# A change to a kernel

A Trainium2 kernel in Tile. Each change is traced through the code before it is run; then its result is given, and at the end why.

## The inputs

From the reference program:

~~~python
kernel_name = 'mk_conv_attn_hybrid_d4_conv_nchw256_880e36'
~~~

The reference program's inputs, by name, type and shape:

~~~text
x: float32 [2, 256, 48, 48]
L0_conv_ln_g: float32 [256]
L0_conv_ln_b: float32 [256]
L0_conv_pos_scale: float32 [1]
L0_conv_in_proj_w: float32 [1024, 256]
L0_conv_out_proj_w: float32 [256, 512]
L0_conv_conv_w_f: float32 [512, 4]
L0_conv_conv_b_f: float32 [512]
L0_conv_xproj_w_f: float32 [48, 512]
L0_conv_dtproj_w_f: float32 [512, 16]
L0_conv_dtproj_b_f: float32 [512]
L0_conv_A_log_f: float32 [512, 16]
L0_conv_D_f: float32 [512]
L0_conv_conv_w_b: float32 [512, 4]
L0_conv_conv_b_b: float32 [512]
L0_conv_xproj_w_b: float32 [48, 512]
L0_conv_dtproj_w_b: float32 [512, 16]
L0_conv_dtproj_b_b: float32 [512]
L0_conv_A_log_b: float32 [512, 16]
L0_conv_D_b: float32 [512]
L1_conv_Wqkv: float32 [256, 768]
L1_conv_bqkv: float32 [768]
L1_conv_dw_w: float32 [256, 1, 3, 3]
L1_conv_dw_b: float32 [256]
L1_conv_Wproj: float32 [256, 256]
L1_conv_bproj: float32 [256]
L1_conv_bn1_g: float32 [256]
L1_conv_bn1_b: float32 [256]
L1_conv_bn1_m: float32 [256]
L1_conv_bn1_v: float32 [256]
L1_conv_alpha1: float32 [1]
L1_conv_Wfc1: float32 [256, 2048]
L1_conv_bfc1: float32 [2048]
L1_conv_Wfc2: float32 [2048, 256]
L1_conv_bfc2: float32 [256]
L1_conv_bn2_g: float32 [256]
L1_conv_bn2_b: float32 [256]
L1_conv_bn2_m: float32 [256]
L1_conv_bn2_v: float32 [256]
L1_conv_alpha2: float32 [1]
L2_attn_W_embed: float32 [3, 768, 256]
L2_attn_b_embed: float32 [3, 768]
L2_attn_W_out: float32 [256, 768]
L2_attn_b_out: float32 [256]
L2_ffn_W_gat: float32 [256, 16]
L2_ffn_att_src: float32 [4, 4]
L2_ffn_att_dst: float32 [4, 4]
L2_ffn_b_gat: float32 [16]
L2_ffn_ln_gamma: float32 [16]
L2_ffn_ln_beta: float32 [16]
L2_ffn_W1: float32 [4, 256, 512]
L2_ffn_b1: float32 [4, 512]
L2_ffn_W2: float32 [4, 512, 256]
L2_ffn_b2: float32 [4, 256]
L2_ffn_edge_index: int32 [2, 1048576]
L3_attn_q_weight: float32 [256, 256]
L3_ffn_gate_w: float32 [256, 8]
L3_ffn_gate_b: float32 [8]
L3_ffn_w1: float32 [8, 256, 1024]
L3_ffn_b1: float32 [8, 1024]
L3_ffn_w2: float32 [8, 1024, 256]
L3_ffn_b2: float32 [8, 256]
~~~

## The kernel

This version passes the check below. Parts that the changes do not touch are left out, as marked.

~~~python
from contextlib import ExitStack
from itertools import chain, islice
import numpy as np
import concourse.bass as bass
import concourse.tile as tile
from concourse import bass_isa, mybir
from concourse._compat import with_exitstack
from concourse.masks import make_identity
F32 = mybir.dt.float32
I32 = mybir.dt.int32
BF16 = mybir.dt.bfloat16
AF = mybir.ActivationFunctionType
ALU = mybir.AluOpType
AX = mybir.AxisListType
PSUM = bass.MemoryType.PSUM
DRAM = bass.MemoryType.DRAM
P = 128
NB, C, HH, WW = 2, 256, 48, 48
L = HH * WW
T = NB * L
NT = T // P
W = 384
NCH = L // W
_VEC = [
    ("pos_scale", 1), ("ln_g", 2), ("ln_b", 2),
    ("conv_w_f", 16), ("conv_b_f", 4), ("dt_b_f", 4), ("A_log_f", 64), ("D_f", 4),
    ("conv_w_b", 16), ("conv_b_b", 4), ("dt_b_b", 4), ("A_log_b", 64), ("D_b", 4),
    ("bq", 2), ("dw_w", 18), ("dw_b", 2), ("bproj", 2),
# ... lines 29 to 35 stand in the diff
    _VOFF[_n] = (_NV, _w)
    _NV += _w
class Env:
    def __init__(self, ctx, tc, p):
        nc = self.nc = tc.nc
        self.tc, self.p, self.n_pools = tc, p, 0
        const = ctx.enter_context(tc.tile_pool(name="const", bufs=1))
        self.const = const
        self.dram = ctx.enter_context(tc.tile_pool(name="dram", bufs=1, space=DRAM))
        self.vec = const.tile([P, _NV], F32, name="vec")
        nc.sync.dma_start(self.vec, p["vecs"])
        self.ident = const.tile([P, P], F32, name="ident")
        make_identity(nc, self.ident)
        self.mean_c = const.tile([P, P], F32, name="mean_c")
        nc.vector.memset(self.mean_c, 1.0 / C)
        self.eps = {}
        for e in (1e-5, 1e-6):
            t = const.tile([P, 1], F32, name=f"eps{len(self.eps)}")
            nc.vector.memset(t, e)
            self.eps[e] = t
        self.x1_d = [self.dram.tile([P, 2, L], F32, name=f"x1_d{b}") for b in range(NB)]
        self.gmat = const.tile([P, P], F32, name="gmat")
        with tc.tile_pool(name="envw", bufs=1) as wp:
            same_block(self, wp, self.gmat, 3, 1.0 / 8)
            self.hmask = const.tile([P, P], F32, name="hmask")
            same_block(self, wp, self.hmask, 5, 32**-0.5)
        self.gn = const.tile([P, NB, 2, 2], F32, name="gn")
        self.st = const.tile([P, NB, 2, NCH, 6], F32, name="st")
        self.qc_d = self.dram.tile([P, NCH, 2, W], F32, name="qc_d")
        self.gm_d = self.dram.tile([3, 2, P, 2 * C], F32, name="gm_d")
        self.ub = const.tile([P, 3, 2, 2], F32, name="ub")
# ... lines 67 to 69 left out
    def v(self, name, a=0, n=None):
        off, w = _VOFF[name]
        n = w - a if n is None else n
        return self.vec[:, off + a : off + a + n]
def bc(ap, shape, axis):
    return ap.unsqueeze(axis).to_broadcast(shape)
def layernorm(E, wp, ps, src, dst, eps):
    nc = E.nc
    w = src.shape[2]
# ... lines 79 to 81 left out
    mp = ps.tile([P, w], F32, tag="ln", name="ln_mean")
# ... lines 83 to 89 left out
    vp = ps.tile([P, w], F32, tag="ln", name="ln_var")
    nc.tensor.matmul(vp, lhsT=E.mean_c, rhs=half, start=True, stop=True)
    rs = wp.tile([P, w], F32, tag="ln_rs", name="ln_rs")
    nc.scalar.activation(rs, vp, AF.Sqrt, bias=E.eps[eps])
# ... lines 94 to 106 left out
def add_products(E, tmp, eng, xr, acc):
    nc = E.nc
    HN = W // 2
# ... lines 110 to 124 left out
def run(steps):
# ... lines 126 to 143 left out
    nc.scalar.activation(gr, gv, AF.Sqrt, bias=E.eps[1e-5])
# ... lines 145 to 151 left out
def layer0(ctx, E):
    nc, tc, p = E.nc, E.tc, E.p
    NS, DB, TB = 16, 4, 3
    TILES = NS * DB
    READY = 54
    D = DB * P
    NX = 3 * NS
    EXP_AHEAD, DB_AHEAD, LAG = 6, 2, 10
    big = ctx.enter_context(tc.tile_pool(name="l0big", bufs=1))
    dr = ctx.enter_context(tc.tile_pool(name="l0d", bufs=2, space=DRAM))
    wp = ctx.enter_context(tc.tile_pool(name="l0w", bufs=2))
    up = ctx.enter_context(tc.tile_pool(name="l0u", bufs=1))
    psd = ctx.enter_context(tc.tile_pool(name="l0ps_d", bufs=3, space=PSUM))
    ps = ctx.enter_context(tc.tile_pool(name="l0ps_s", bufs=1, space=PSUM))
# ... lines 166 to 171 left out
    for b in range(NB):
        xi_d.append(E.dram.tile([P, DB, L + 6], F32, name=f"xi_d{b}"))
        z_d.append(E.dram.tile([P, NCH, TB, D], F32, name=f"z_d{b}"))
        yf_d.append(E.dram.tile([P, NCH, TB, D], F32, name=f"yf_d{b}"))
# ... lines 176 to 206 left out
        nc.scalar.activation(rs, vp, AF.Sqrt, bias=E.eps[1e-5])
# ... lines 208 to 248 left out
    first = project_in(0, 0)
# ... lines 250 to 281 left out
    def prepare(b, s, step, c, got):
# ... lines 283 to 322 left out
        got.append(dict(b=b, s=s, step=step, c=c, fwd=fwd, xs=xs, y=y, bcd=bcd))
# ... lines 324 to 342 left out
        ln = up.tile([P, DB, W], F32, tag="ln", name="ln")
        nc.scalar.activation(u, ex, AF.Identity, bias=one)
# ... lines 345 to 391 left out
    def head_products():
        DT, D = 6, 768
        for h, m, z in [(h, m, z) for h in range(3) for m in range(2) for z in range(2)]:
# ... lines 395 to 410 left out
            if z == 0:
                part = up.tile([P, 2 * C], F32, tag="rs", name="part")
# ... lines 413 to 432 left out
                nc.vector.tensor_tensor(ub[:, 1:2], ub[:, 1:2], E.v("b_out", m, 1), ALU.add)
            yield 0.9
    N_HEADS = 12 * 6 + 2 + 6 * (1 + 3 * 3 + 2) + 6 * (1 + 4 + 2)
    def contexts():
        flat = w_in.rearrange("p k m -> p (k m)")
# ... lines 438 to 447 left out
        def normed(c):
            xn = up.tile([P, 2, W], F32, tag="pos", name="xn0")
            nc.sync.dma_start(xn, E.x1_d[0][:, :, c * W : (c + 1) * W])
            for k in range(2):
                nc.scalar.activation(
                    xn[:, k, :], xn[:, k, :], AF.Identity,
                    bias=off[:, k : k + 1], scale=E.gn[:, 0, 1, k : k + 1],
                )
            return xn
        for c in range(NCH):
            xn = normed(c)
            yield 0
            one_, two = (
                up.tile([P, 2, W], F32, tag=t, name="kv").rearrange("p k w -> p (k w)")
# ... lines 462 to 516 left out
    order = [
# ... lines 518 to 536 left out
    def scale_b(g, j):
        if g * DB < last:
# ... lines 539 to 541 left out
            to, at, b_n = dbt[g][:, j, :], pc["dtt"][:, j, :], pc["bt"][:, j, n : n + 1]
# ... lines 543 to 629 left out
    after = None
    for i in range(len(order)):
# ... lines 632 to 643 left out
        at = LAG + 1
# ... lines 645 to 647 left out
        if (b, s, step) == (1, "f", 1):
            ways[1].append([group_stats(E, up, lambda: hold(1)[:, 0:2], 0), 3, 0, 20, 0])
            at = 20
        if i == 0:
            ways[1].append([project_in(*pieces[0]), N_IN, -1, 19, 0])
            at = 20
# ... lines 654 to 700 left out
        after = project_out(b, c, pc["y"]) if s == "b" else None
    later.sort(key=lambda e: e[0])
# ... lines 703 to 710 left out
    col = wp.tile([P, P], I32, tag="sb_col", name="sb_col")
    nc.gpsimd.iota(col, pattern=[[1, P]], base=0, channel_multiplier=0)
# ... lines 713 to 715 left out
def normalize_piece(E, wp, ps, c, eps=1e-5):
# ... lines 717 to 723 left out
    wp = ctx.enter_context(tc.tile_pool(name="l1w", bufs=2))
# ... lines 725 to 748 left out
    ps = ctx.enter_context(tc.tile_pool(name="l1ps", bufs=3, space=PSUM))
# ... lines 750 to 760 left out
    def fetch(c):
        q = wp.tile([P, 2, W], F32, tag="q", name="q")
        nc.sync.dma_start(q, E.qc_d[:, c])
        for m in range(2):
            nc.gpsimd.tensor_copy(
                img[:, m, 1 + c * RW : 1 + (c + 1) * RW, 1 : WW + 1],
                q[:, m].rearrange("p (r w) -> p r w", w=WW),
            )
# ... lines 769 to 857 left out
                hid = wp.tile([P, FG, W], F32, tag="hid", name="hid", bufs=3)
# ... lines 859 to 914 left out
def layer2_attn(ctx, E):
# ... lines 916 to 927 left out
    wp = ctx.enter_context(tc.tile_pool(name="l2w", bufs=2))
    ps = ctx.enter_context(tc.tile_pool(name="l2ps", bufs=3, space=PSUM))
# ... lines 930 to 946 left out
    for b in range(NB):
# ... lines 948 to 955 left out
        for h in range(NH):
# ... lines 957 to 1002 left out
            for m in range(2):
                for g in range(2):
                    o = t0 + h * S + g * HW2
                    py = ps.tile([P, HW2], F32, tag="mm", name="py")
                    for k in range(2):
                        nc.tensor.matmul(
                            py, lhsT=gm[:, h, k, C + m * P : C + (m + 1) * P],
# ... lines 1010 to 1018 left out
class Edges:
# ... lines 1020 to 1022 left out
    def __init__(self, ctx, E):
        nc, tc, p = E.nc, E.tc, E.p
        self.EP = EP = p["g_edge_index"].shape[1] // P
        self.SB = EP // self.NL
        keep = ctx.enter_context(tc.tile_pool(name="gkept", bufs=1))
        self.slots = keep.tile([P, self.NL, self.SLOT], F32, name="slots")
        self.oth = keep.tile([P, self.NO], F32, name="oth")
        self.cnt = keep.tile([P, NT], F32, name="cnt")
        self.left = keep.tile([P, self.NL], F32, name="left")
        self.rounds = keep.tile([P, 1], I32, name="rounds")
        self.iota = keep.tile([P, P], I32, name="iota")
        self.lo_row = keep.tile([P, P], F32, name="lo_row")
        self.NR = EP + self.NL * self.SLOT
        self.keys_d = E.dram.tile([P, EP], F32, name="keys_d")
        self.rest_d = E.dram.tile([P, self.NR], F32, name="rest_d")
        nc.gpsimd.iota(self.iota, pattern=[[1, P]], base=0, channel_multiplier=0)
        nc.vector.tensor_copy(self.lo_row, self.iota)
    def sort_list(self, E, wp, j):
        nc, p = E.nc, E.p
        SB = self.SB
        js = slice(j * SB, (j + 1) * SB)
# ... lines 1044 to 1058 left out
        part = wp.tile([P, SB], F32, tag="part", name="part", bufs=2)
# ... lines 1060 to 1068 left out
    def sort_rest(self, E, wp):
# ... lines 1070 to 1073 left out
        some, more = extra[:, : NL * FIRST], extra[:, NL * FIRST :]
        for out, a, b in ((some, 0, FIRST), (more, FIRST, SLOT)):
            part = self.slots[:, :, a:b]
# ... lines 1077 to 1086 left out
        both = wp.tile([P, NL // 2], F32, tag="both", name="both")
# ... lines 1088 to 1095 left out
    def count_last(self, E):
# ... lines 1097 to 1100 left out
        with (
            tc.tile_pool(name="gcnt", bufs=1) as wp,
            tc.tile_pool(name="gcntps", bufs=1, space=PSUM) as ps,
        ):
# ... lines 1105 to 1107 left out
            ids = wp.tile([P, HI, GC], BF16, name="ids")
# ... lines 1109 to 1119 left out
            for g in range(n // GC):
                gs = slice(g * GC, (g + 1) * GC)
                ol = wp.tile([P, GC, LO], BF16, tag="ol16", name="ol16", bufs=2)
# ... lines 1123 to 1134 left out
def target_maxima(E, edges, t_src, taken, best):
    nc, tc = E.nc, E.tc
    H, F = 4, t_src.shape[1]
    EP = edges.EP
    QT = 1
    QW = QT * P
    with (
        tc.tile_pool(name="gmax", bufs=1) as wp,
        tc.tile_pool(name="gmaxps", bufs=2, space=PSUM) as ps,
    ):
# ... lines 1145 to 1147 left out
        with tc.For_i(0, n_taken, 1):
            top = wp.tile([P, H, QW], F32, tag="top", name="top")
            ids = wp.tile([P, QW], F32, tag="ids", name="ids")
            ids_i = wp.tile([P, QW], I32, tag="ids_i", name="ids_i")
            for q in range(NT // QT):
# ... lines 1153 to 1155 left out
                for part in range(2):
                    keys = wp.tile([P, EP // 2], F32, tag="keys", name="keys")
                    nc.sync.dma_start(keys, edges.keys_d[:, part * (EP // 2) : (part + 1) * (EP // 2)])
                    with tc.For_i(0, EP // 2, 1) as j:
                        key = wp.tile([P, 1], F32, tag="key", name="key")
# ... lines 1161 to 1166 left out
                        gs = wp.tile([P, F], F32, tag="gs", name="gs")
                        nc.gpsimd.indirect_dma_start(
                            out=gs, out_offset=None, in_=t_src[:, :],
                            in_offset=bass.IndirectOffsetOnAxis(ap=sidx, axis=0),
# ... lines 1171 to 1173 left out
                        low = wp.tile([P, QW], F32, tag="low", name="low")
# ... lines 1175 to 1181 left out
                for h in range(H):
                    for i in range(QT):
                        tp = ps.tile([P, P], F32, tag="tp", name="tp")
# ... lines 1185 to 1187 left out
def decode(nc, wp, bits, sidx, didx):
    nc.vector.tensor_scalar(sidx, bits, 13, 0x1FFF, ALU.logical_shift_right, ALU.bitwise_and)
    nc.vector.tensor_scalar(sidx, sidx, -1.0, float(T - 1), ALU.mult, ALU.add)
    none = wp.tile(list(bits.shape), F32, tag="none", name="none")
# ... lines 1192 to 1194 left out
def add_edges(E, pools, keys, t_src, t_dst, lo_row, hi_row, fp, beside=None):
    nc = E.nc
    H, X, F, HI = 4, 4, 20, NT
    GQ = 8
# ... lines 1199 to 1212 left out
    for q in range(n // GQ):
        gs = cp.tile([P, GQ, F], F32, tag="gs", name="gs")
        gd = cp.tile([P, GQ, 2 * H], F32, tag="gd", name="gd")
        for j in range(GQ):
            o = q * GQ + j
            nc.gpsimd.indirect_dma_start(
                out=gs[:, j, :], out_offset=None, in_=t_src[:, :],
                in_offset=bass.IndirectOffsetOnAxis(ap=sidx[:, o : o + 1], axis=0),
            )
            nc.gpsimd.indirect_dma_start(
                out=gd[:, j, :], out_offset=None, in_=t_dst[:, :],
                in_offset=bass.IndirectOffsetOnAxis(ap=didx[:, o : o + 1], axis=0),
# ... lines 1225 to 1228 left out
    for q, (gs, gd) in enumerate(got):
# ... lines 1230 to 1244 left out
        for j in range(GQ):
            o = q * GQ + j
            ol = cp.tile([P, P], F32, tag="ol", name="ol", bufs=4)
# ... lines 1248 to 1258 left out
def graph_scores(E, xn, g, edges, beside, n_beside):
    nc, tc, p = E.nc, E.tc, E.p
    H, X, F, HI = 4, 4, 20, NT
    DUMMY = T
    with ExitStack() as ctx:
        keep = ctx.enter_context(tc.tile_pool(name="gkeep", bufs=1))
# ... lines 1265 to 1270 left out
        with tc.tile_pool(name="gnode", bufs=1) as wp:
# ... lines 1272 to 1281 left out
            with tc.tile_pool(name="gnps", bufs=2, space=PSUM) as ps:
# ... lines 1283 to 1315 left out
            far = wp.tile([P, NT, H], F32, name="far")
# ... lines 1317 to 1349 left out
            none = wp.tile([1, 2 * H], F32, name="none")
# ... lines 1351 to 1372 left out
        with (
            tc.tile_pool(name="goi", bufs=1) as ip,
            tc.tile_pool(name="goc", bufs=8) as cp,
            tc.tile_pool(name="gops", bufs=1, space=PSUM) as ps,
# ... lines 1377 to 1383 left out
        with (
            tc.tile_pool(name="gloop", bufs=1) as ip,
            tc.tile_pool(name="gcol", bufs=2) as cp,
            tc.tile_pool(name="gps", bufs=1, space=PSUM) as ps,
        ):
            with tc.For_i(0, n_rounds, 1):
                k8 = ip.tile([P, NP * 8], F32, tag="k8", name="k8")
                for j in range(NP):
                    part = ip.tile([P, 1024], F32, tag="rest", name="rest", bufs=2)
# ... lines 1393 to 1400 left out
        with tc.tile_pool(name="gsc", bufs=1) as wp:
# ... lines 1402 to 1405 left out
            full = [P, NT, H * X]
# ... lines 1407 to 1432 left out
            rank = wp.tile([P, NT, X], F32, name="rank")
# ... lines 1434 to 1451 left out
def layer2_ffn(ctx, E, edges):
    nc, tc, p = E.nc, E.tc, E.p
    NX, FT = 4, 4
    FQ, HN = FT // 2, W // 2
    AHEAD, BESIDE, EARLY = 2, 6, 8
    big = ctx.enter_context(tc.tile_pool(name="l2fbig", bufs=1))
    xn = E.xn
    w1 = big.tile([P, NX, 2, 512], F32, name="w1")
    w2 = big.tile([P, NX, FT, C], F32, name="w2")
# ... lines 1461 to 1466 left out
    ps = ctx.enter_context(tc.tile_pool(name="l2fps", bufs=1, space=PSUM))
    with (
        tc.tile_pool(name="l2fln", bufs=2) as lw,
        tc.tile_pool(name="l2fpl", bufs=2, space=PSUM) as psl,
# ... lines 1471 to 1486 left out
    def up(e, right, hid):
# ... lines 1488 to 1526 left out
    def down(c, e, hid):
# ... lines 1528 to 1539 left out
    def pieces(a, b):
        before = iter(())
        for c in range(a, b):
            right = right_x(c, wp)
            for e in range(NX):
                hid = wp.tile([P, FQ, 2, 2, HN], F32, tag="hid", name="hid")
# ... lines 1546 to 1549 left out
                before = down(c, e, hid)
# ... lines 1551 to 1554 left out
        tc.tile_pool(name="l2fw", bufs=2) as wp,
        tc.tile_pool(name="l2ft", bufs=1) as tmp,
        tc.tile_pool(name="l2fpo", bufs=1, space=PSUM) as pso,
    ):
        graph_scores(E, xn, g, edges, (pieces(0, AHEAD), pieces(AHEAD, BESIDE)), n_beside)
        with (
            tc.tile_pool(name="l2fgt", bufs=2) as wg,
            tc.tile_pool(name="l2fpg", bufs=2, space=PSUM) as psg,
        ):
            for c in range(T // W):
                tp = psg.tile([NX, W], F32, tag="gp", name="tp")
# ... lines 1566 to 1571 left out
    late = ctx.enter_context(tc.tile_pool(name="l2flate", bufs=2))
    wp, tmp = late, ctx.enter_context(tc.tile_pool(name="l2flt", bufs=1))
# ... lines 1574 to 1580 left out
    b2 = late.tile([NX, 3, P], F32, tag="b2", name="b2", bufs=1)
# ... lines 1582 to 1587 left out
    def join(c):
        gb = spread(c)
        xr = E.xres[:, :, c * W : (c + 1) * W]
        for e in range(NX):
            ye = late.tile([P, 2, W], F32, tag="ye", name="ye", bufs=3)
# ... lines 1593 to 1597 left out
    def values(c, e, hid, gb):
# ... lines 1599 to 1614 left out
        nc.vector.tensor_tensor(scaled, scaled, bc(gb[:, e], [P, FT, W], 1), ALU.mult)
        b11, b12, b21, b22 = (hid[:, :, r, h] for r in range(2) for h in range(2))
# ... lines 1617 to 1619 left out
        for q in range(FQ):
            for o, s in enumerate((1, 6, 2, 3, 4, 5, 7)):
# ... lines 1622 to 1629 left out
    items = [(c, e) for c in range(EARLY, T // W) for e in range(NX)]
    waiting, norms, joined = [], iter(()), 0
    joins = chain.from_iterable(join(c) for c in range(EARLY))
    for d in range(len(items) + 2):
        if d < len(items):
# ... lines 1635 to 1637 left out
            hid = late.tile([P, FQ, 2, 2, HN], F32, tag="hid", name="hid", bufs=3)
            steps = up(e, right, hid)
            waiting.append((c, e, hid, gb))
# ... lines 1641 to 1644 left out
        for k, _ in enumerate(steps):
            for _ in range((1, 1, 4, 4, 0, 4, 2)[k]):
                next(beside, None)
            if k % 3 == 2:
                next(joins, None)
            if k > 1 and k % 2 == 0:
                next(norms, None)
        run(beside)
        if d % 2 == 1 and joined < EARLY:
            norms = chain(norms, normalize_piece(E, tmp, psn, joined))
            joined += 1
        if now and now[1] == NX - 1:
            norms = chain(norms, normalize_piece(E, tmp, psn, now[0]))
    run(joins)
# ... lines 1659 to 1664 stand in the diff
        self.NJ = NJ = self.NX * self.JT
        NX = self.NX
        self.wp = wp
        self.xt_d = E.dram.tile([T, C], F32, name="xt_d")
        self.out_row = keep.tile([JP, NJ], I32, name="out_row")
        self.token = keep.tile([JP, NJ], I32, name="token")
        self.share_s = keep.tile([JP, NJ], F32, name="share_s")
        self.tg = wp.tile([P, 2, P + NX], F32, name="tg")
        nc.sync.dma_start(self.tg[:, :, P:], p["m_gate_w"].rearrange("(k p) e -> p k e", p=P))
        nc.vector.tensor_copy(self.tg[:, :, :P], bc(E.ident, [P, 2, P], 1))
        self.lg = wp.tile([P, NT, NX], F32, name="lg")
        self.gsum = wp.tile([P, NX], F32, name="gsum")
        self.both = wp.tile([P, NX], F32, name="both")
        self.gb = wp.tile([P, NX], F32, name="gb")
        nc.sync.dma_start(self.gb, p["m_gate_b"].partition_broadcast(P))
        ids_i = wp.tile([P, P], I32, name="ids_i")
        nc.gpsimd.iota(ids_i, pattern=[[1, P]], base=0, channel_multiplier=0)
        self.ids = wp.tile([P, P], F32, name="ids")
        nc.vector.tensor_copy(self.ids, ids_i)
        part_i = wp.tile([P, 1], I32, name="part_i")
        nc.gpsimd.iota(part_i, pattern=[[0, 1]], base=0, channel_multiplier=1)
        part = wp.tile([P, 1], F32, name="part")
        nc.vector.tensor_copy(part, part_i)
        self.firsts = wp.tile([P, self.JT - 1], F32, name="firsts")
        nc.vector.tensor_scalar(self.firsts, self.ids[:, 1 : self.JT], float(JP), None, ALU.mult)
        self.upto = wp.tile([P, P], F32, name="upto")
        nc.vector.tensor_scalar(self.upto, self.ids, part, None, ALU.is_ge)
        self.ones = wp.tile([P, P], F32, name="ones")
        nc.vector.memset(self.ones, 1.0)
        tid_i = wp.tile([P, NT], I32, name="tid_i")
        nc.gpsimd.iota(tid_i, pattern=[[P, NT]], base=1, channel_multiplier=1)
        self.tid = wp.tile([P, NT], F32, name="tid")
# ... lines 1697 to 1703 stand in the diff
        gp = ps.tile([P, self.NX], F32, tag="ln", name="gp")
        nc.tensor.matmul(gp, lhsT=self.ones, rhs=self.both, start=True, stop=True)
        nc.vector.tensor_copy(self.gsum, gp)
    def take(self, E, c, lw, psl):
        nc = E.nc
        TG, NX = self.TG, self.NX
        xtok = lw.tile([P, TG, C], F32, tag="gate_x", name="gate_x")
        raw = lw.tile([P, TG, NX], F32, tag="gate_raw", name="gate_raw")
        st = lw.tile([P, TG, 6], F32, tag="gate_st", name="gate_st")
        mv = lw.tile([P, TG, 2], F32, tag="gate_mv", name="gate_mv")
        for i in range(TG):
            o = slice(c * W + i * P, c * W + (i + 1) * P)
            xp = psl.tile([P, 2, P + NX], F32, tag="ln", name="xp")
            for k in range(2):
                nc.tensor.matmul(
                    xp[:, k, :], lhsT=E.xres[:, k, o], rhs=self.tg[:, k, :], start=True, stop=True
                )
            nc.scalar.copy(xtok[:, i, :].rearrange("p (k m) -> p k m", k=2), xp[:, :, :P])
            nc.vector.tensor_copy(raw[:, i], xp[:, 0, P:])
            nc.vector.tensor_tensor(raw[:, i], raw[:, i], xp[:, 1, P:], ALU.add)
# ... lines 1724 to 1727 left out
        nc.scalar.activation(rs, mv[:, :, 1], AF.Sqrt, bias=E.eps[1e-5])
        nc.vector.reciprocal(rs, rs)
        full = [P, TG, NX]
        lg = self.lg[:, c * TG : (c + 1) * TG]
        nc.vector.tensor_tensor(lg, bc(mv[:, :, 0], full, 2), bc(self.gsum, full, 1), ALU.mult)
        nc.vector.tensor_tensor(lg, raw, lg, ALU.subtract)
        nc.vector.tensor_tensor(lg, lg, bc(rs, full, 2), ALU.mult)
        nc.vector.tensor_tensor(lg, lg, bc(self.gb, full, 1), ALU.add)
# ... lines 1736 to 1744 left out
    def place(self, E, a, b, ps):
        nc = E.nc
        NX, CAP, JT, JP, NJ = self.NX, self.CAP, self.JT, self.JP, self.NJ
        ids, ones = self.ids, self.ones
        n = b - a
        bs = slice(a, b)
        full = [P, n, NX]
        class wp:
            @staticmethod
            def tile(shape, dtype, name, tag=None, bufs=None):
                if shape[1] != n:
                    return self.wp.tile(shape, dtype, tag=tag, name=name, bufs=bufs)
                most = [shape[0], NT // NB] + list(shape[2:])
                return self.wp.tile(most, dtype, tag=tag, name=name)[:, :n]
        pb = wp.tile(full, F32, tag="pb", name="pb")
        red = wp.tile([P, n], F32, tag="red", name="red")
        nc.vector.tensor_reduce(red, self.lg[:, bs], AX.X, ALU.max)
        nc.vector.tensor_tensor(pb, self.lg[:, bs], bc(red, full, 2), ALU.subtract)
        nc.scalar.activation(pb, pb, AF.Exp)
        oh = wp.tile(full, F32, tag="oh", name="oh")
        nc.vector.tensor_scalar(oh, pb, 1.0, float(NX), ALU.is_lt, ALU.mult)
        nc.vector.tensor_tensor(oh, oh, bc(ids[:, :NX], full, 1), ALU.add)
        idx = wp.tile([P, n], F32, tag="idx", name="idx")
        nc.vector.tensor_reduce(idx, oh, AX.X, ALU.min)
        nc.vector.tensor_tensor(oh, bc(ids[:, :NX], full, 1), bc(idx, full, 2), ALU.is_equal)
        both = ps.tile([P, 2, NT // NB, NX], F32, tag="ln", name="both")
        pp, tp = both[:, 0, :n], both[:, 1, :n]
        nc.tensor.matmul(pp, lhsT=self.upto, rhs=oh, start=True, stop=False, skip_group_check=True)
        nc.tensor.matmul(tp, lhsT=ones, rhs=oh, start=False, stop=True, skip_group_check=True)
        run = wp.tile(full, F32, tag="run", name="run")
        if n > self.TG:
            tot = wp.tile(full, F32, tag="tot", name="tot")
            nc.vector.tensor_copy(tot, tp)
            for e in range(NX):
                nc.vector.tensor_tensor_scan(
                    run[:, :, e], ones[:, :n], tot[:, :, e], self.before[:, e : e + 1],
                    ALU.mult, ALU.add,
                )
            if b < NT:
                nc.vector.tensor_copy(self.before, run[:, n - 1, :])
            nc.vector.tensor_tensor(run, run, tot, ALU.subtract)
        else:
# ... lines 1787 to 1794 stand in the diff
        nc.vector.tensor_tensor(run, run, pp, ALU.add)
        nc.vector.tensor_tensor(run, run, oh, ALU.mult)
        pos = wp.tile([P, n], F32, tag="pos", name="pos")
        nc.vector.tensor_reduce(pos, run, AX.X, ALU.add)
        nc.vector.tensor_scalar(pos, pos, -1.0, None, ALU.add)
        hi = wp.tile([P, n], F32, tag="hi", name="hi")
        part = wp.tile([P, n, JT - 1], F32, tag="part", name="part")
        nc.vector.tensor_tensor(
            part, bc(self.firsts, [P, n, JT - 1], 1), bc(pos, [P, n, JT - 1], 2), ALU.is_le
        )
        nc.vector.tensor_reduce(hi, part, AX.X, ALU.add)
        lo = wp.tile([P, n], F32, tag="lo", name="lo")
        nc.vector.scalar_tensor_tensor(lo, hi, float(-JP), pos, ALU.mult, ALU.add)
        nc.vector.scalar_tensor_tensor(hi, idx, float(JT), hi, ALU.mult, ALU.add)
        over = wp.tile([P, n], F32, tag="over", name="over")
        nc.vector.tensor_scalar(over, pos, float(CAP), float(NX * CAP), ALU.is_ge, ALU.mult)
        nc.vector.tensor_tensor(hi, hi, over, ALU.add)
        rhs = wp.tile([P, n, 2, NJ], F32, tag="rhs", name="rhs")
        table = [P, n, NJ]
        nc.vector.tensor_tensor(
            rhs[:, :, 0, :], bc(ids[:, :NJ], table, 1), bc(hi, table, 2), ALU.is_equal
        )
        nc.vector.tensor_tensor(rhs[:, :, 1, :], rhs[:, :, 0, :], bc(share, table, 2), ALU.mult)
# ... lines 1818 to 1840 stand in the diff
    MT = L // P
    MQ, HN = MT // 2, W // 2
    xn = E.xn
    with (
        tc.tile_pool(name="l3big", bufs=1) as big,
        tc.tile_pool(name="l3w", bufs=2) as wp,
        tc.tile_pool(name="l3t", bufs=1) as tmp,
        tc.tile_pool(name="l3lw", bufs=2) as lw,
        tc.tile_pool(name="l3ps", bufs=1, space=PSUM) as ps,
        tc.tile_pool(name="l3po", bufs=1, space=PSUM) as pso,
    ):
# ... lines 1852 to 1855 left out
        class ln1:
            @staticmethod
            def tile(shape, dtype, tag, name):
                pool, own = {"ln_half": (tmp, "p1"), "ln_sq": (wp, "tv"), "ln_rs": (tmp, "u2")}[tag]
                return pool.tile(shape, dtype, tag=own, name=name)
        n = NT // NB
        gate.sums(E, psl)
        behind = normalize_piece(E, ln1, psl, T // W - 1)
# ... lines 1864 to 1879 left out
        def by_token(b, xtok):
            for i in range(MQ):
                tp = ps.tile([P, 2, 2, P], F32, tag="yv"[i % 2], name="tp")
# ... lines 1883 to 1904 left out
        def scores(pair, out):
            at = wp.tile([P, 4, 2, HN], F32, tag="at", name="at", bufs=3)
# ... lines 1907 to 1939 left out
        def values(q, h, at, tv):
# ... lines 1941 to 1952 left out
            if i:
                next(behind, None)
            if i == MQ - 1:
                xr = E.xres[:, :, b * L + c * W : b * L + (c + 1) * W]
                add_products(E, tmp, nc.vector if (b, c) == (NB - 1, NCH - 1) else nc.gpsimd, xr, acc)
                run(behind)
                behind = gate.take(E, b * NCH + c, lw, psl)
                if c == NCH - 1 and b < NB - 1:
                    behind = chain(behind, gate.place(E, b * n, (b + 1) * n, psl))
                elif c == NCH - 3 and b == NB - 1:
                    behind = chain(behind, gate.place(E, b * n, NT - 2 * gate.TG, psl))
                elif c == NCH - 2 and b == NB - 1:
                    behind = chain(behind, gate.place(E, NT - 2 * gate.TG, NT - gate.TG, psl))
# ... lines 1966 to 1968 left out
        for d in range(0, len(quads) + 4, 2):
            pair = quads[d : d + 2]
            if pair and pair[0][1:] == (0, 0):
                b = pair[0][0]
                x = xn[:, :, b * L : (b + 1) * L].rearrange("p k (i h q) -> p k i h q", h=2, q=P)
                run(queries(b, 0))
# ... lines 1975 to 1983 left out
            for k, _ in enumerate(scores(pair, waiting) if pair else range(1)):
                for _ in range((0, 0, 4, 4, 0, 4, 2)[k] if pair else 14):
                    next(beside, None)
                if k in (1, 4):
                    next(side, None)
            run(beside)
            if pair and (d == 0 or d == len(quads) // 2 + 2):
                tokens[pair[0][0]] = xtok = big.tile([P, MQ, 2, 2, P], F32, tag="xtok", name="xtok")
                run(by_token(pair[0][0], xtok))
        run(behind)
# ... lines 1994 to 2021 stand in the diff
    ):
# ... lines 2023 to 2115 stand in the diff
        tc.tile_pool(name="l3yps", bufs=3, space=PSUM) as ps,
    ):
        for c in range(NT // TG):
            yt = wp.tile([P, TG, C], F32, tag="yt", name="yt")
            nc.sync.dma_start(
                yt, y_tok[c * W : (c + 1) * W, :].rearrange("(i p) d -> p i d", p=P)
            )
            for k in range(2):
                yp = ps.tile([P, W], F32, tag="yp", name="yp")
                for i in range(TG):
                    nc.tensor.transpose(
                        yp[:, i * P : (i + 1) * P], yt[:, i, k * P : (k + 1) * P], E.ident
# ... lines 2128 to 2139 left out
def hybrid_kernel(ctx: ExitStack, tc: tile.TileContext, p: dict):
    E = Env(ctx, tc, p)
    layer0(E)
    with tc.tile_pool(name="resid", bufs=1) as held, tc.tile_pool(name="norm", bufs=1) as pool:
        E.xres = held.tile([P, 2, T], F32, name="xres")
        load_x(E, 1, 0)
        E.xn = pool.tile([P, 2, T], F32, name="xn")
        with ExitStack() as kept:
# ... lines 2148 to 2155 left out
def _pos_table():
    import numpy as np
    f = np.float32
    inv = f(1.0) / np.power(f(10000.0), np.arange(0, C, 2, dtype=f) / f(C))
    s = inv.astype(f)[:, None] * np.arange(L, dtype=f)[None, :]
    return np.concatenate([np.sin(s), np.cos(s)], axis=0).astype(f)
def lay_out(i):
    import numpy as np
    def cols(a):
        a = np.asarray(a).reshape(-1, P, *np.asarray(a).shape[1:])
        return np.moveaxis(a, 1, 0).reshape(P, -1)
    def one(a):
        return np.broadcast_to(np.asarray(a).reshape(1, 1), (P, 1))
    l0, l1 = "L0_conv_", "L1_conv_"
    v = {
        "pos_scale": one(i[l0 + "pos_scale"]), "ln_g": cols(i[l0 + "ln_g"]), "ln_b": cols(i[l0 + "ln_b"]),
        "bq": cols(np.asarray(i[l1 + "bqkv"])[:C]), "dw_w": cols(np.asarray(i[l1 + "dw_w"]).reshape(C, 9)),
# ... lines 2173 to 2179 stand in the diff
            v[f"{n}_{s}"] = cols(i[f"{l0}{src}_{s}"])
    for n in ("dw_b", "bproj", "bn1_g", "bn1_b", "bn1_m", "bn1_v", "bfc1", "bfc2", "bn2_g", "bn2_b", "bn2_m", "bn2_v"):
        v[n] = cols(i[l1 + n])
    a = {"vecs": np.concatenate([v[n] for n, _ in _VEC], axis=1)}
    a["x"] = np.asarray(i["x"]).reshape(NB, C, L)
    a["pos"] = _pos_table()
    a["in_proj_wT"] = np.asarray(i[l0 + "in_proj_w"]).T
    a["out_proj_wT"] = np.asarray(i[l0 + "out_proj_w"]).T
    for s in "fb":
        a[f"xproj_wT_{s}"] = np.asarray(i[f"{l0}xproj_w_{s}"]).T
        a[f"dtproj_wT_{s}"] = np.asarray(i[f"{l0}dtproj_w_{s}"]).T
    for n in ("Wqkv", "bqkv", "Wproj", "Wfc1", "Wfc2"):
        a[n] = np.asarray(i[l1 + n])
    a["W_embed"] = np.asarray(i["L2_attn_W_embed"])
    a["W_outT"] = np.asarray(i["L2_attn_W_out"]).T
# ... lines 2195 to 2202 stand in the diff
    from concourse.bass_utils import run_bass_kernel_spmd
    nc = bacc.Bacc("TRN2", target_bir_lowering=False, num_devices=1)
    arrays = {f"in_{k}": a for k, a in lay_out(inputs).items()}
    p = {
        k[3:]: nc.dram_tensor(k, a.shape, mybir.dt.from_np(a.dtype), kind="ExternalInput").ap()
        for k, a in arrays.items()
    }
    p["out"] = nc.dram_tensor("out_0", (NB, C, L), F32, kind="ExternalOutput").ap()
# ... lines 2211 to 2213 left out
    return r.results[0]["out_0"].reshape(NB, C, HH, WW)
~~~

## The check

Each version is built for the chip and then run in the instruction-level simulator with its race detector on. The run must end, and the outputs must be finite and agree with the reference within bounds. A version can fail by a data race, a semaphore race, a deadlock, NaN or inf, wrong values, a read of memory that it has not written, or a refusal by the build. The simulator fills memory that was never written with NaN and refuses most reads of bytes that still belong to an earlier tile. Tile gives a tile its slot at its first write; tiles of one tag take their slots in the order in which the code first writes them, while other ready work may be reordered; a deadlock over slots is found when the kernel is built. The race detector takes semaphore waits and drains, with what follows from them, as order. Queue order serves between TensorE's matmuls and transposes, except in the row-tile case below; on another engine it does not order a compute instruction's write after an earlier compute instruction's read, whatever the distance. It also counts as data races, when nothing orders them, two engines on one PSUM bank and 32-partition quadrant, reads included; two matmuls from different row tiles of one tiling mode into one bank and quadrant; and two Pool instructions in which different Q7 cores both read or both write the same 16 partitions, the cores being counted from each operand's start partition. A wait on an engine's compute instruction covers its earlier compute instructions. Most reads of SBUF or PSUM bytes last written under another tensor's name are refused, padding included.

## Change 1, to the kernel above

~~~diff
--- before.py
+++ after.py
@@ -29,7 +29,7 @@
     ("bn1_g", 2), ("bn1_b", 2), ("bn1_m", 2), ("bn1_v", 2), ("alpha1", 1),
     ("bfc1", 16), ("bfc2", 2),
     ("bn2_g", 2), ("bn2_b", 2), ("bn2_m", 2), ("bn2_v", 2), ("alpha2", 1),
-    ("b_embed", 18), ("b_out", 2), ("e_b1", 16), ("e_b2", 8), ("m_b1", 64),
+    ("b_embed", 18), ("b_out", 2), ("e_b1", 16), ("e_b2", 8),
 ]
 _VOFF, _NV = {}, 0
 for _n, _w in _VEC:
@@ -1659,6 +1659,7 @@
     run(norms)
 class Gate:
     NX, CAP, JT, TG = 8, 720, 6, 3
+    TJ = 3
     def __init__(self, E, keep, wp):
         nc, p = E.nc, E.p
         self.JP = JP = self.CAP // self.JT
@@ -1697,7 +1698,67 @@
         nc.vector.tensor_copy(self.tid, tid_i)
         self.before = wp.tile([P, NX], F32, name="before")
         nc.vector.memset(self.before, 0.0)
-        self.table = wp.tile([JP, 2, NJ], F32, name="table")
+        self.table = wp.tile([2 * NJ, JP], F32, name="table")
+        self.orders(E, keep, part)
+    def orders(self, E, keep, part):
+        nc, wp = E.nc, self.wp
+        NJ, TJ = self.NJ, self.TJ
+        self.NS = NS = NJ // TJ
+        N2 = 2 * NJ
+        self.expert = keep.tile([P, NS], I32, name="expert")
+        self.n_tiles = keep.tile([P, 1], I32, name="n_tiles")
+        second = wp.tile([P, 1], F32, name="second")
+        nc.vector.tensor_scalar(second, part, float(NJ), None, ALU.is_ge)
+        col = wp.tile([P, 1], F32, name="col")
+        nc.vector.scalar_tensor_tensor(col, second, float(-NJ), part, ALU.mult, ALU.add)
+        self.first = wp.tile([P, NS], F32, name="first")
+        nc.vector.tensor_scalar(self.first, self.ids[:, :NS], float(TJ), None, ALU.mult)
+        self.offset = wp.tile([P, 1], F32, name="offset")
+        past = wp.tile([P, NS], F32, name="past")
+        nc.vector.tensor_scalar(past, self.first, -1.0, col, ALU.mult, ALU.add)
+        self.mine = wp.tile([P, NS], F32, name="mine")
+        nc.vector.tensor_scalar(self.mine, past, 0.0, None, ALU.is_ge)
+        low = wp.tile([P, NS], F32, name="low")
+        nc.vector.tensor_scalar(low, past, float(TJ), None, ALU.is_lt)
+        nc.vector.tensor_tensor(self.mine, self.mine, low, ALU.mult)
+        nc.vector.tensor_tensor(past, past, self.mine, ALU.mult)
+        nc.vector.tensor_reduce(self.offset, past, AX.X, ALU.add)
+        self.target = wp.tile([P, 2, NJ], F32, name="target")
+        far = wp.tile([P, 2], F32, name="far")
+        nc.vector.tensor_scalar(far[:, 0:1], second, -9999.0, None, ALU.mult)
+        nc.vector.tensor_scalar(far[:, 1:2], second, 9999.0, -9999.0, ALU.mult, ALU.add)
+        nc.vector.tensor_tensor(
+            self.target, bc(self.ids[:, :NJ], [P, 2, NJ], 1), bc(far, [P, 2, NJ], 2), ALU.add
+        )
+        self.which = wp.tile([P, self.NX, NS // self.NX], F32, name="which")
+        nc.vector.tensor_copy(self.which, bc(self.ids[:, : self.NX], list(self.which.shape), 2))
+    def order(self, E, ps):
+        nc, wp = E.nc, self.wp
+        NX, NJ, NS, TJ, JP = self.NX, self.NJ, self.NS, self.TJ, self.JP
+        on = wp.tile([P, NX, NS // NX], F32, name="on")
+        for g in range(NS // NX):
+            nc.vector.tensor_scalar(on[:, :, g], self.before, float(g * TJ * JP), None, ALU.is_gt)
+        flat = on.rearrange("p e g -> p (e g)")
+        rank = wp.tile([P, NS], F32, name="rank")
+        nc.vector.tensor_tensor_scan(rank, self.ones[:, :NS], flat, 0.0, ALU.mult, ALU.add)
+        nc.vector.tensor_copy(self.n_tiles, rank[:, NS - 1 :])
+        nc.vector.tensor_scalar(rank, rank, float(TJ), 997.0, ALU.mult, ALU.add)
+        nc.vector.tensor_tensor(rank, rank, flat, ALU.mult)
+        nc.vector.tensor_scalar(rank, rank, -1000.0, None, ALU.add)
+        full = [P, NS, NS]
+        is_at = wp.tile(full, F32, name="is_at")
+        nc.vector.tensor_tensor(is_at, bc(rank, full, 1), bc(self.first, full, 2), ALU.is_equal)
+        nc.vector.tensor_tensor(
+            is_at, is_at, bc(self.which.rearrange("p e g -> p (e g)"), full, 1), ALU.mult
+        )
+        nc.vector.tensor_reduce(self.expert, is_at, AX.X, ALU.add)
+        at = wp.tile([P, 1], F32, name="at")
+        nc.vector.tensor_tensor(rank, rank, self.mine, ALU.mult)
+        nc.vector.tensor_reduce(at, rank, AX.X, ALU.add)
+        nc.vector.tensor_tensor(at, at, self.offset, ALU.add)
+        move = wp.tile([P, 2, NJ], F32, name="move")
+        nc.vector.tensor_scalar(move, self.target, at, None, ALU.is_equal)
+        return move
     def sums(self, E, ps):
         nc = E.nc
         nc.vector.tensor_tensor(self.both, self.tg[:, 0, P:], self.tg[:, 1, P:], ALU.add)
@@ -1787,8 +1848,9 @@
             nc.vector.tensor_copy(run[:, 0, :], self.before)
             for i in range(n - 1):
                 nc.vector.tensor_tensor(run[:, i + 1, :], run[:, i, :], tp[:, i, :], ALU.add)
-            if b < NT:
-                nc.vector.tensor_tensor(self.before, run[:, n - 1, :], tp[:, n - 1, :], ALU.add)
+            nc.vector.tensor_tensor(self.before, run[:, n - 1, :], tp[:, n - 1, :], ALU.add)
+        if b == NT:
+            move = self.order(E, ps)
         share = wp.tile([P, n], F32, tag="share", name="share")
         nc.vector.tensor_reduce(share, pb, AX.X, ALU.add)
         nc.vector.reciprocal(share, share)
@@ -1818,23 +1880,30 @@
         nc.vector.tensor_tensor(
             rhs[:, :, 0, :], rhs[:, :, 0, :], bc(self.tid[:, bs], table, 2), ALU.mult
         )
-        tb = ps.tile([JP, 2, NJ], F32, tag="ln", name="tb")
+        tb = ps.tile([2 * NJ, JP], F32, tag="ln", name="tb")
         for i in range(n):
             ol = wp.tile([P, JP], F32, tag="ol", name="ol", bufs=3)
             nc.vector.tensor_scalar(ol, ids[:, :JP], lo[:, i : i + 1], None, ALU.is_equal)
-            nc.tensor.matmul(tb, lhsT=ol, rhs=rhs[:, i], start=i == 0, stop=i == n - 1)
+            nc.tensor.matmul(
+                tb, lhsT=rhs[:, i].rearrange("p a j -> p (a j)"), rhs=ol, start=i == 0, stop=i == n - 1
+            )
         if a == 0:
             nc.vector.tensor_copy(self.table, tb)
         else:
             nc.vector.tensor_tensor(self.table, self.table, tb, ALU.add)
         if b == NT:
-            nc.vector.tensor_scalar(self.token, self.table[:, 0, :], -1.0, 0.0, ALU.add, ALU.max)
-            nc.vector.tensor_copy(self.share_s, self.table[:, 1, :])
+            both = ps.tile([JP, 2, NJ], F32, tag="ln", name="moved")
+            nc.tensor.matmul(
+                both.rearrange("p a j -> p (a j)"), lhsT=self.table,
+                rhs=move[: 2 * NJ].rearrange("p a j -> p (a j)"), start=True, stop=True,
+            )
+            nc.vector.tensor_scalar(self.token, both[:, 0, :], -1.0, 0.0, ALU.add, ALU.max)
             none = self.wp.tile([JP, NJ], F32, tag="none", name="none")
-            nc.vector.tensor_scalar(none, self.table[:, 0, :], 0.0, float(T + 1), ALU.is_equal, ALU.mult)
+            nc.vector.tensor_scalar(none, both[:, 0, :], 0.0, float(T + 1), ALU.is_equal, ALU.mult)
             nc.vector.scalar_tensor_tensor(
-                self.out_row, self.table[:, 0, :], -1.0, none, ALU.add, ALU.add
-            )
+                self.out_row, both[:, 0, :], -1.0, none, ALU.add, ALU.add
+            )
+            nc.vector.tensor_copy(self.share_s, both[:, 1, :])
         yield
 def layer3_attn(E, gate, psl):
     nc, tc, p = E.nc, E.tc, E.p
@@ -1994,28 +2063,16 @@
 @with_exitstack
 def layer3(ctx, E):
     nc, tc, p = E.nc, E.tc, E.p
-    NX, FT, CAP, JT = Gate.NX, 8, Gate.CAP, Gate.JT
-    JP = CAP // JT
-    HC = CAP // 2
+    FT, TJ = 8, Gate.TJ
+    JP = Gate.CAP // Gate.JT
+    TS = TJ * JP
     FMAX = 3.4028234663852886e38
     keep = ctx.enter_context(tc.tile_pool(name="l3keep", bufs=1))
-    wt1 = [ctx.enter_context(tc.tile_pool(name="l3wt", bufs=1))]
     y_tok = E.dram.tile([T + 1, C], F32, name="y_tok")
     zero = keep.tile([P, C], F32, name="zero")
     nc.gpsimd.memset(zero, 0.0)
     for i in range(NT):
         nc.sync.dma_start(y_tok[i * P : (i + 1) * P, :], zero)
-    def weights1(e):
-        w1 = wt1[e % 2].tile([P, 2, FT * P], F32, tag="w1", name="w1")
-        nc.sync.dma_start(w1, p["m_w1"][e].rearrange("(k p) m -> p k m", p=P))
-        return w1
-    def weights2(e):
-        w2 = wts.tile([P, FT, C], F32, tag="w2", name="w2")
-        nc.sync.dma_start(w2, p["m_w2"][e].rearrange("(k p) m -> p k m", p=P))
-        b2 = wts.tile([P, C], F32, tag="b2", name="b2")
-        nc.sync.dma_start(b2, p["m_b2"][e].partition_broadcast(P))
-        return w2, b2
-    ready1 = weights1(0)
     with (
         tc.tile_pool(name="l3gate", bufs=1) as gp,
         tc.tile_pool(name="l3ln", bufs=1, space=PSUM) as psl,
@@ -2023,93 +2080,96 @@
         gate = Gate(E, keep, gp)
         layer3_attn(E, gate, psl)
         run(gate.place(E, NT - gate.TG, NT, psl))
-    token, share_s, out_row = gate.token, gate.share_s, gate.out_row
-    wt1.append(ctx.enter_context(tc.tile_pool(name="l3wt1", bufs=1)))
-    wts = ctx.enter_context(tc.tile_pool(name="l3wt2", bufs=2))
-    ready2 = weights2(0)
-    limit = wt1[1].tile([P, 2, C], F32, name="limit")
+    token, share_s, out_row, NS = gate.token, gate.share_s, gate.out_row, gate.NS
+    wts = ctx.enter_context(tc.tile_pool(name="l3wt", bufs=2))
+    limit = keep.tile([P, 2, C], F32, name="limit")
     nc.vector.memset(limit[:, 0, :], 1e4)
     nc.vector.memset(limit[:, 1, :], -1e4)
+    def weights(s):
+        e = nc.values_load(gate.expert[0:1, s : s + 1], engines=[mybir.EngineType.SP], min_val=0, max_val=gate.NX - 1)
+        up = wts.tile([P, 2 * FT * P + FT], F32, tag="up", name="up")
+        nc.sync.dma_start(up, p["m_up"][bass.ds(e, 1)].rearrange("o p m -> p (o m)"))
+        down = wts.tile([P, (FT + 1) * C], F32, tag="down", name="down")
+        nc.sync.dma_start(down, p["m_down"][bass.ds(e, 1)].rearrange("o p m -> p (o m)"))
+        return up, down
     with (
         tc.tile_pool(name="l3x", bufs=2) as wp,
         tc.tile_pool(name="l3xps", bufs=2, space=PSUM) as ps,
     ):
-        def fetch(e):
-            xe = wp.tile([JP, JT, C], F32, tag="xe", name="xe")
-            for j in range(JT):
-                o = e * JT + j
+        def fetch(s):
+            xe = wp.tile([JP, TJ, C], F32, tag="xe", name="xe")
+            for j in range(TJ):
+                o = s * TJ + j
                 nc.gpsimd.indirect_dma_start(
                     out=xe[:, j, :], out_offset=None, in_=gate.xt_d[:, :],
                     in_offset=bass.IndirectOffsetOnAxis(ap=token[:, o : o + 1], axis=0),
                 )
             return xe
         def turn(xe):
-            xT = wp.tile([P, 2, CAP], F32, tag="xT", name="xT")
-            for g in range(2):
+            xT = wp.tile([P, 2, TS], F32, tag="xT", name="xT")
+            for k in range(2):
+                tp = ps.tile([P, TS], F32, tag="tp", name="tp")
+                for j in range(TJ):
+                    nc.tensor.transpose(
+                        tp[:, j * JP : (j + 1) * JP], xe[:, j, k * P : (k + 1) * P], E.ident[:JP, :JP],
+                    )
+                nc.vector.tensor_copy(xT[:, k], tp)
+            return xT
+        def experts(s, ready):
+            (up, down), xT, xe = ready
+            more = s + 1 < NS
+            w1 = up[:, : 2 * FT * P].rearrange("p (k m) -> p k m", k=2)
+            w2 = down[:, : FT * C].rearrange("p (f m) -> p f m", f=FT)
+            b2 = down[:, FT * C :]
+            wts_next = weights(s + 1) if more else None
+            hid = wp.tile([P, FT, TS], F32, tag="hid", name="hid")
+            for f in range(FT):
+                ph = ps.tile([P, TS], F32, tag="ph", name="ph")
                 for k in range(2):
-                    tp = ps.tile([P, HC], F32, tag="tp", name="tp")
-                    for j in range(JT // 2):
-                        nc.tensor.transpose(
-                            tp[:, j * JP : (j + 1) * JP],
-                            xe[:, g * (JT // 2) + j, k * P : (k + 1) * P], E.ident[:JP, :JP],
-                        )
-                    nc.vector.tensor_copy(xT[:, k, g * HC : (g + 1) * HC], tp)
-            return xT
-        xT = turn(fetch(0))
-        xe = fetch(1)
-        for e in range(NX):
-            w1, (w2, b2) = ready1, ready2
-            if e + 1 < NX:
-                ready1, ready2 = weights1(e + 1), weights2(e + 1)
-            hid = wp.tile([P, FT, CAP], F32, tag="hid", name="hid")
-            for f in range(FT):
-                for g in range(2):
-                    gs = slice(g * HC, (g + 1) * HC)
-                    ph = ps.tile([P, HC], F32, tag="ph", name="ph")
-                    for k in range(2):
-                        nc.tensor.matmul(
-                            ph, lhsT=w1[:, k, f * P : (f + 1) * P], rhs=xT[:, k, gs],
-                            start=k == 0, stop=k == 1,
-                        )
-                    nc.scalar.activation(
-                        hid[:, f, gs], ph, AF.Relu, bias=E.v("m_b1", e * FT + f, 1)
+                    nc.tensor.matmul(
+                        ph, lhsT=w1[:, k, f * P : (f + 1) * P], rhs=xT[:, k], start=k == 0, stop=k == 1,
                     )
-            if e + 1 < NX:
-                xT = turn(xe)
-            if e + 2 < NX:
-                xe = fetch(e + 2)
-            JG = 2 if e + 1 < NX else 1
-            for j0 in range(0, JT, JG):
-                ye = wp.tile([JP, 2, C], F32, tag="ye", name="ye")[:, :JG]
-                for j in range(JG):
+                o = 2 * FT * P + f
+                nc.scalar.activation(hid[:, f], ph, AF.Relu, bias=up[:, o : o + 1])
+            xT_next = turn(xe) if more else None
+            xe_next = fetch(s + 2) if s + 2 < NS else None
+            for js in ((0, 1), (2,)):
+                n = len(js)
+                ye = wp.tile([JP, 2, C], F32, tag="ye", name="ye")[:, :n]
+                for i, j in enumerate(js):
                     py = ps.tile([JP, C], F32, tag="py", name="py")
                     for f in range(FT):
-                        o = (j0 + j) * JP
                         nc.tensor.matmul(
-                            py, lhsT=hid[:, f, o : o + JP], rhs=w2[:, f, :],
+                            py, lhsT=hid[:, f, j * JP : (j + 1) * JP], rhs=w2[:, f, :],
                             start=f == 0, stop=f == FT - 1,
                         )
-                    nc.vector.tensor_tensor(ye[:, j, :], py, b2[:JP, :], ALU.add)
-                    o = e * JT + j0 + j
-                    nc.vector.tensor_scalar(
-                        ye[:, j, :], ye[:, j, :], share_s[:, o : o + 1], None, ALU.mult
-                    )
-                fin = wp.tile([JP, 2, C], F32, tag="fin", name="fin")[:, :JG]
+                    nc.vector.tensor_tensor(ye[:, i, :], py, b2[:JP, :], ALU.add)
+                    o = s * TJ + j
+                    nc.vector.tensor_scalar(ye[:, i, :], ye[:, i, :], share_s[:, o : o + 1], None, ALU.mult)
+                fin = wp.tile([JP, 2, C], F32, tag="fin", name="fin")[:, :n]
                 nc.gpsimd.memset(fin, 0.0)
-                is_num = wp.tile([JP, 2, C], I32, tag="is_num", name="is_num")[:, :JG]
+                is_num = wp.tile([JP, 2, C], I32, tag="is_num", name="is_num")[:, :n]
                 nc.vector.tensor_tensor(is_num, ye, ye, ALU.is_equal)
                 nc.vector.copy_predicated(fin, is_num, ye)
-                for s, op in enumerate((ALU.is_gt, ALU.is_lt)):
-                    inf = wp.tile([JP, 2, C], I32, tag="inf", name="inf")[:, :JG]
-                    nc.vector.tensor_scalar(inf, ye, -FMAX if s else FMAX, None, op)
-                    for j in range(JG):
-                        nc.vector.copy_predicated(fin[:, j, :], inf[:, j, :], limit[:JP, s, :])
-                for j in range(JG):
-                    o = e * JT + j0 + j
+                for q, op in enumerate((ALU.is_gt, ALU.is_lt)):
+                    inf = wp.tile([JP, 2, C], I32, tag="inf", name="inf")[:, :n]
+                    nc.vector.tensor_scalar(inf, ye, -FMAX if q else FMAX, None, op)
+                    for i in range(n):
+                        nc.vector.copy_predicated(fin[:, i, :], inf[:, i, :], limit[:JP, q, :])
+                for i, j in enumerate(js):
+                    o = s * TJ + j
                     nc.gpsimd.indirect_dma_start(
-                        out=y_tok[:, :], in_=fin[:, j, :], in_offset=None,
+                        out=y_tok[:, :], in_=fin[:, i, :], in_offset=None,
                         out_offset=bass.IndirectOffsetOnAxis(ap=out_row[:, o : o + 1], axis=0),
                     )
+            return wts_next, xT_next, xe_next
+        ready = weights(0), turn(fetch(0)), fetch(1)
+        ready = experts(0, ready)
+        n_tiles = nc.values_load(gate.n_tiles[0:1, 0:1], min_val=1, max_val=NS)
+        with ExitStack() as taken:
+            for s in range(1, NS):
+                taken.enter_context(tc.If(n_tiles > s))
+                ready = experts(s, ready)
     TG = gate.TG
     with (
         tc.tile_pool(name="l3y", bufs=4) as wp,
@@ -2173,7 +2233,7 @@
         "alpha1": one(i[l1 + "alpha1"]), "alpha2": one(i[l1 + "alpha2"]),
         "b_embed": cols(np.asarray(i["L2_attn_b_embed"]).reshape(-1)), "b_out": cols(i["L2_attn_b_out"]),
         "e_b1": cols(np.asarray(i["L2_ffn_b1"]).reshape(-1)),
-        "e_b2": cols(np.asarray(i["L2_ffn_b2"]).reshape(-1)), "m_b1": cols(np.asarray(i["L3_ffn_b1"]).reshape(-1)),
+        "e_b2": cols(np.asarray(i["L2_ffn_b2"]).reshape(-1)),
     }
     for s in "fb":
         for n, src in (("conv_w", "conv_w"), ("conv_b", "conv_b"), ("dt_b", "dtproj_b"), ("A_log", "A_log"), ("D", "D")):
@@ -2195,8 +2255,13 @@
     for n in ("W_gat", "att_src", "att_dst", "b_gat", "ln_gamma", "ln_beta", "W1", "W2", "b2", "edge_index"):
         a["g_" + n] = np.asarray(i["L2_ffn_" + n])
     a["q_weight"] = np.asarray(i["L3_attn_q_weight"])
-    for n in ("gate_w", "gate_b", "w1", "w2", "b2"):
+    for n in ("gate_w", "gate_b"):
         a["m_" + n] = np.asarray(i["L3_ffn_" + n])
+    w1, b1, w2, b2 = (np.asarray(i["L3_ffn_" + n]) for n in ("w1", "b1", "w2", "b2"))
+    a["m_up"] = np.concatenate([np.stack([cols(x) for x in w1]), np.stack([cols(x) for x in b1])], axis=2)
+    a["m_down"] = np.concatenate(
+        [np.stack([cols(x) for x in w2]), np.broadcast_to(b2[:, None, :], (b2.shape[0], P, C))], axis=2
+    )
     return {k: np.ascontiguousarray(x) for k, x in a.items()}
 def kernel(**inputs):
     import concourse.bacc as bacc
~~~

### Trace

1. The hunks in order.
   - `_VEC` loses `m_b1`.
   - `Gate` gains `TJ = 3`. `table` turns from [120, 2, 48] to [96, 120].
   - `orders` adds constants in `l3gate`, plus `expert` [P,16] and `n_tiles` [P,1] as I32 in `keep`.
   - `order` builds `on`, `rank`, `is_at`, `at` and `move`.
   - `place` always updates `before` in its short branch, calls `order` at `b == NT`, swaps the matmul operands for `tb`, and adds PSUM tile "moved" under tag `ln`.
   - `layer3` drops the early weight pool. It loops over 16 half-expert tiles, loads weights at a register index, and nests 15 `tc.If` blocks.
   - `lay_out` drops `m_b1` and packs `m_up` and `m_down`.

2. Is `m_b1` still read? Its only printed reader, `bias=E.v("m_b1", e * FT + f, 1)`, is removed. The vector entry leaves both `_VEC` and the `v` dictionary, so the concatenation matches.

3. Constants. NJ = 8*6 = 48, NS = 16, JP = 120. At partition 50: second = 1, col = 2, past = 2 - first = 2, -1, ..., so `mine` holds only tile 0 and offset is 2. At partition 47: col 47, past at first=45 is 2, so tile 15, offset 2. At partition 100, col is 52 and past at 45 is 7, so no tile matches. Those rows are cut by `move[: 2 * NJ]`. The scalars `part`, `col` and `second` are written before use. `part` shares a name with the later tag in `place`, but its last reads in `orders` precede the first `place` write, so the slot passes on in order.

4. Does `target` keep both halves apart? With second=0, far is (0, -9999). With second=1 it is (-9999, 0). Row 0..47 can match only half 0 and row 48..95 only half 1. Matching values are 0..47.

5. Ranks. `on[:, :, g]` tests count > 360*g, and flat index e*2+g equals the column number divided by 3, since `hi = idx*6 + hi`. The scan gives 1-based ranks. rank*3 + 997, times flat, minus 1000 gives 3*(rank-1) where on, and -1000 where off. Off rows give `at` of -1000..-998, which equals neither 0..47 nor -9999..-9952. Example: expert 0 has 500 tokens and expert 1 has 300. Tiles 0, 1 and 2 get positions 0, 3 and 6, and tile 3 is off. Counts above 720 keep both tiles on.

6. Does `expert` get the right number? `is_at[p,i,k]` compares rank[k] to first[i] and multiplies by which[k] = k//2. Summing over k gives slot i's expert, and 0 for unused slots, which lies in 0..7. The output is I32 from an add `tensor_reduce`. Could the builder count this as low-precision accumulation? The values are at most 7 and the word is 4 bytes. The printed lines do not decide the builder's test, and the Trainium skill does not say.

7. Is `before` complete at `order`? The last call is `place(E, NT - gate.TG, NT, psl)`, with n = 3 = TG, so the else branch runs. It copies the old `before` into run, then writes `before` as run[:,2] + tp[:,2]. The ones-matmul replicates totals on every partition. `order` follows in code and reads the finished total; the dependency is tracked.

8. `tb`: lhsT = rhs[:, i] flattened to [128, 96], rhs = ol [128, 120], output [96, 120], 480 B in one bank. Row a*48+j, column lo. `self.table` has the same shape and the first call copies all of it. Every `rhs` byte of the n rows is written first, so no NaN enters.

9. The move matmul: lhsT = table [96,120], rhs = [96,96], output [120,96]. K = 96 matches, 384 B fits a bank, and all operands are F32. "moved" takes the single `ln` slot after `tb`. The reader of `tb` is the table add, which precedes it. `pp` of the old `both` was read in the run addition, before `tb`. No slot cycle appears. The later readers are VectorE, each with one PSUM input; `none` is in SBUF.

10. Empty columns give 0, so token = max(-1,0) = 0 and out_row = -1 + 4609 = 4608 = T, the dummy row of `y_tok` [T+1, C]. The speculative `fetch(s + 2)` past the used tiles reads row 0, in bounds.

11. Space. Attention loses an 8192 B weight slot and gains about 1 KiB for `is_at`, 2 KiB for `limit`, and small rows. Later, weights take 2*(8224+9216) = 34880 B against 2*(8192+8192+1024) = 34816 B, while `hid` halves. PSUM: tp, ph and py at 1440 B or less, 2 each, six banks.

12. Packing. cols(w1[e]) is [128, 2*1024] and the bias adds 8, giving 2056 columns. `up[:, o : o+1]` with o = 2048+f is b1[f*128+p]. cols(w2[e]) is [128, 8*256] plus b2 on all partitions, and `down` is 9*256 wide. The views agree.

13. Slots across the loop. `experts(0)` uses up0 and writes up1. In If 1, `weights(2)` needs up0, whose last reader came earlier. xe: 0 and 1, then turn(1) before fetch(2). s=7: turn(8), fetch(9). s=15: no next. Two buffers suffice.

14. Does a skipped branch leave someone waiting? Ifs nest, so tiles made in body s are used only deeper. Tile schedules an If as a unit and adds its semaphores. `n_tiles` is loaded by default on every engine, while `expert` is loaded on SP, the issuer of its DMAs. Whether the join handles 15 levels and tiles crossing it is not decided by the printed lines, and no mismatch shows.

15. Are all output rows covered? `y_tok` is zeroed for T rows first. Tiles 0..n_tiles-1 cover all kept tokens, and total > 0 gives n_tiles >= 1. The tracker sees each scatter and the final read of `y_tok`.

16. Weighing. Indices, shapes and sentinels close. The riskiest new access is the register-indexed weight load after `expert`. It is closed by the reduce that writes every `expert` entry in `order`, before the values_load. Remaining doubts are the I32 reduce and the deep Ifs. The forecast is a pass.

Verdict before the run: it passes the check (chance of passing: 69 in 100).

### Result

The version was refused by the build.

~~~text
ValueError: Not accumulating in float32! This might be a precision bug. Fix or silence `with nc.allow_low_precision(reason=...):`
  line 2082, in layer3: run(gate.place(E, NT - gate.TG, NT, psl))
  line 126, in run: for _ in steps:
  line 1853, in place: move = self.order(E, ps)
  line 1754, in order: nc.vector.tensor_reduce(self.expert, is_at, AX.X, ALU.add)
~~~

## Trying a fix

Step 6 of the trace already asked this question and left it open. The refusal names `nc.vector.tensor_reduce(self.expert, is_at, AX.X, ALU.add)`: an add reduce whose output `expert` is I32. The sum needs an F32 tile, and a `tensor_copy` then converts it. `n_tiles` already goes that way, and the other new add reduces write F32.

~~~diff
--- before.py
+++ after.py
@@ -1752,5 +1752,7 @@
             is_at, is_at, bc(self.which.rearrange("p e g -> p (e g)"), full, 1), ALU.mult
         )
-        nc.vector.tensor_reduce(self.expert, is_at, AX.X, ALU.add)
+        chosen = wp.tile([P, NS], F32, name="chosen")
+        nc.vector.tensor_reduce(chosen, is_at, AX.X, ALU.add)
+        nc.vector.tensor_copy(self.expert, chosen)
         at = wp.tile([P, 1], F32, name="at")
         nc.vector.tensor_tensor(rank, rank, self.mine, ALU.mult)
~~~

Every add reduce in `order` now ends in F32, and the copy to I32 is exact for 0 to 7. The new tile `chosen` costs 64 B a partition in `l3gate`, under a name not used elsewhere in print. The refusal came before `layer3` traced its experts, so the register-indexed weight loads, the 15 nested `tc.If` blocks and the space total are still untested. They carry most of the risk. Chance of passing: 66 in 100.

The patched version deadlocked.

~~~text
DeadlockException: Deadlock detected!
Tile up_43975 (needed by I-43964, BassTileConditionalBlock from kernel.py::2171) is waiting for a slot of tag 'up' (without tag= or offset=, a tile's tag is its name) of pool 'l3wt' (bufs=2); all of that tag's slots are held by up_43687, up_43838.
If the tiles on a line above must be live at the same time, raise bufs= for their tag or give some of them another tag.
  line 2278, in kernel: with tile.TileContext(nc) as tc:
~~~

### A second try, on top of the first

The first try's cause was right and its fault is gone; a second one that it hid now shows. `up_43975` waits in tag `up` of `l3wt`, whose two slots are held. The held tiles are likely `weights(1)` and `weights(2)`, and the wanted one `weights(3)`: the numbers lie a body apart. Body s writes `weights(s + 1)`, which `experts` reads inside the next `tc.If`. A block is scheduled as a unit, so a tile from before it that it reads stays held until it closes, and every later block is nested in it. Inside block 2 the tiles of bodies 1 and 2 therefore stay live. Step 13 counted program order only. `down`, `xT` and `xe` cross the same way. More bufs would need a slot per level; instead each body makes what it reads.

~~~diff
--- before.py
+++ after.py
@@ -2118,11 +2118,10 @@
                 nc.vector.tensor_copy(xT[:, k], tp)
             return xT
-        def experts(s, ready):
-            (up, down), xT, xe = ready
-            more = s + 1 < NS
+        def experts(s):
+            up, down = weights(s)
+            xT = turn(fetch(s))
             w1 = up[:, : 2 * FT * P].rearrange("p (k m) -> p k m", k=2)
             w2 = down[:, : FT * C].rearrange("p (f m) -> p f m", f=FT)
             b2 = down[:, FT * C :]
-            wts_next = weights(s + 1) if more else None
             hid = wp.tile([P, FT, TS], F32, tag="hid", name="hid")
             for f in range(FT):
@@ -2134,6 +2133,4 @@
                 o = 2 * FT * P + f
                 nc.scalar.activation(hid[:, f], ph, AF.Relu, bias=up[:, o : o + 1])
-            xT_next = turn(xe) if more else None
-            xe_next = fetch(s + 2) if s + 2 < NS else None
             for js in ((0, 1), (2,)):
                 n = len(js)
@@ -2165,12 +2162,10 @@
                         out_offset=bass.IndirectOffsetOnAxis(ap=out_row[:, o : o + 1], axis=0),
                     )
-            return wts_next, xT_next, xe_next
-        ready = weights(0), turn(fetch(0)), fetch(1)
-        ready = experts(0, ready)
+        experts(0)
         n_tiles = nc.values_load(gate.n_tiles[0:1, 0:1], min_val=1, max_val=NS)
         with ExitStack() as taken:
             for s in range(1, NS):
                 taken.enter_context(tc.If(n_tiles > s))
-                ready = experts(s, ready)
+                experts(s)
     TG = gate.TG
     with (
~~~

No tile of `l3wt`, `l3x` or `l3xps` is now read in a block deeper than the one that writes it, so each can be released before the next `tc.If` opens and two slots serve. Space is unchanged, and the tiles used still run in order. The loads no longer run ahead, which is not a fault of correctness. Untested remain the waits at 15 joined levels, the register-indexed loads and the values. Chance of passing: 73 in 100.

The patched version passed the check.

The run confirms both repairs together under the check; no run tested the second alone, and the patched version was not run on a chip. That `weights(1)` and `weights(2)` held the slots stays an inference. The patch cures both faults and keeps the skipping of unused tiles. It gives up the loads, fetches and turns issued ahead, in `experts(0)` as well, which stands outside every `tc.If`.

## Why change 1 failed

The first rule is the builder's: it goes by the dtype of an add reduction's output, not by the size of the values, and refuses while tracing. Before the change neither `expert` nor this reduction existed.

The second rule is about slots. A `tc.If` block is scheduled as a discrete unit, so a tile from outside it that it reads keeps its slot until the block ends. With nested blocks that end comes after all deeper ones, and tiles handed from body to body pile up, one per level. Before the change the expert loop was a plain Python loop without `tc.If`, and each `w1` or `xe` gave up its slot after its last reader.

On a chip. The build refuses this version, so no program exists and nothing reaches a chip.

The trace in hindsight. Step 6 reached the right line and named the right check, then left it open: "The values are at most 7 and the word is 4 bytes. The printed lines do not decide the builder's test". Neither the range nor the width answers whether the accumulation is in float32, while I32 was printed. The change's own path from `rank` to `self.n_tiles`, and the reductions into F32 tiles such as `pos` and `hi`, set this call apart.

Step 13's "Two buffers suffice" is refuted by the second run: it followed last readers in program order as if the loop were flat. Step 14 said that tiles made in one body are used only deeper, which is the very condition of the deadlock, and took it as a reassurance. Step 16 kept both the I32 reduce and the deep Ifs as remaining doubts, yet forecast a pass. Step 11's six PSUM banks for `tp`, `ph` and `py` agree with the code.

To carry over. When a change adds a `tensor_reduce` with `ALU.add`, check the dtype of its output tile: this builder refuses I32 outside `allow_low_precision`, however small the values, and a reduction into F32 followed by a `tensor_copy` meets the rule. When tiles cross into nested `tc.If` blocks, count each as live until the outermost block that it crosses into closes.
